# A change to a kernel

A Trainium2 kernel in Tile. Each change is traced through the code before it is run; then its result is given, and at the end why.

## The inputs

From the reference program:

~~~python
kernel_name = 'mk_decoder_preln_d2_seqx_r8_2d64e8'
~~~

The reference program's inputs, by name, type and shape:

~~~text
x: float32 [32, 64, 128]
ctx_512: float32 [32, 64, 64]
itok_BxS2xS_0_7: int32 [32, 64, 64]
L0_attn_wq: float32 [128, 128]
L0_attn_bq: float32 [128]
L0_attn_wk: float32 [128, 128]
L0_attn_bk: float32 [128]
L0_attn_wv: float32 [128, 128]
L0_attn_bv: float32 [128]
L0_attn_wo: float32 [128, 128]
L0_attn_bo: float32 [128]
L0_xattn_Wq: float32 [128, 1024]
L0_xattn_Wk: float32 [64, 1024]
L0_xattn_Wv: float32 [64, 1024]
L0_xattn_Wo: float32 [1024, 128]
L0_xattn_bo: float32 [128]
L0_ffn_W1: float32 [128, 32]
L0_ffn_b1: float32 [32]
L0_ffn_W2: float32 [32, 8]
L0_ffn_b2: float32 [8]
L0_ffn_Wa: float32 [8, 128, 512]
L0_ffn_Wb: float32 [8, 512, 128]
L1_attn_Wq: float32 [128, 128]
L1_attn_Wk: float32 [128, 128]
L1_attn_Wv: float32 [128, 128]
L1_attn_Wo: float32 [128, 128]
L1_attn_norm_w: float32 [16]
L1_xattn_proj_in: float32 [8, 256, 128]
L1_xattn_proj_out: float32 [8, 128, 256]
L1_ffn_Wr: float32 [128, 16]
L1_ffn_br: float32 [16]
L1_ffn_W1: float32 [16, 128, 512]
L1_ffn_W3: float32 [16, 128, 512]
L1_ffn_W2: float32 [16, 512, 128]
L1_ffn_gamma: float32 [16, 128]
L1_ffn_beta: float32 [16, 128]
~~~

## The kernel

This version passes the check below. Parts that the changes do not touch are left out, as marked.

~~~python
from contextlib import ExitStack
import concourse.bass as bass
import concourse.tile as tile
from concourse import mybir
from concourse.masks import make_identity
from concourse._compat import with_exitstack
F32 = mybir.dt.float32
I32 = mybir.dt.int32
U32 = mybir.dt.uint32
AF = mybir.ActivationFunctionType
ALU = mybir.AluOpType
AX = mybir.AxisListType
PSUM = bass.MemoryType.PSUM
P = 128
D = 128
B, S = 32, 64
T = B * S
NG = 4
GT = 4
NT = NG * GT
GN = GT * P
EPS = 1e-5
@with_exitstack
def decoder_kernel(ctx: ExitStack, tc: tile.TileContext, a: dict, out: bass.AP):
    nc = tc.nc
    V, A, G, PE = nc.vector, nc.scalar, nc.gpsimd, nc.tensor
    const = ctx.enter_context(tc.tile_pool(name="const", bufs=1))
    small = ctx.enter_context(tc.tile_pool(name="small", bufs=3))
    act = ctx.enter_context(tc.tile_pool(name="act", bufs=2))
    ps1 = ctx.enter_context(tc.tile_pool(name="ps1", bufs=4, space=PSUM))
    ps2 = ctx.enter_context(tc.tile_pool(name="ps2", bufs=2, space=PSUM))
    def bank():
        return ps1.tile([P, 512], F32, tag="b1", name="b1")
    def bank2():
        return ps2.tile([P, 1024], F32, tag="b2", name="b2")
    def v3(ap, n):
        return ap.rearrange("p (a b) -> p a b", a=n)
    def load(name, shape, src, eng=None):
        t = const.tile(shape, F32, tag=name, name=name)
        (eng or nc.sync).dma_start(t, src)
        return t
    def column(name):
        ap = a[name]
        return load(name, [ap.shape[0], 1], ap.unsqueeze(1))
    def bcast(name, eng=None):
        ap = a[name]
        return load(name, [P, ap.shape[0]], ap.partition_broadcast(P), eng)
    x = []
    for g in range(NG):
        xg = const.tile([P, GT, D], F32, tag=f"x{g}", name=f"x{g}")
# ... lines 51 to 71 left out
    gate_w = load(
        "gate_w", [P, NT, 64], a["ctx_sk"].rearrange("(t p) k -> p t k", p=P)
    )
    gate_i = const.tile([P, NT, 64], I32, tag="gate_i", name="gate_i")
# ... lines 76 to 79 left out
    ident = const.tile([P, P], F32, tag="ident", name="ident")
    make_identity(nc, ident)
    nhalf = const.tile([P, 32], F32, tag="nhalf", name="nhalf")
    G.memset(nhalf, -0.5)
    def keep(ap, pattern, base, mult, op=ALU.is_ge):
        G.affine_select(
            out=ap, in_=ap, compare_op=op, fill=0.0, base=base,
            pattern=pattern, channel_multiplier=mult,
        )
    def block_mask(name, nblk, width, size):
        m = const.tile([P, nblk, width], F32, tag=name, name=name)
        G.memset(m, 1.0)
        keep(m, [[-size, nblk], [0, width]], 0, 1)
        keep(m, [[size, nblk], [0, width]], size - 1, -1)
        return m
# ... lines 95 to 97 left out
    causal = const.tile([P, P], F32, tag="causal", name="causal")
# ... lines 99 to 101 left out
    def before(n):
        m = const.tile([P, n, n], F32, tag=f"before{n}", name=f"before{n}")
        G.memset(m, 1.0)
        keep(m, [[1, n], [-1, n]], 0, 0, ALU.is_gt)
        return m
    before8 = before(8)
    def rsqrt(dst, src, n, scale=1.0):
        G.tensor_scalar(dst, src, scale, EPS, ALU.mult, ALU.add)
        G.tensor_tensor(dst, dst, nhalf[:, :n], ALU.pow)
    def moments(src):
        st = small.tile([P, GT, 6], F32, tag="st", name="st")
        mv = small.tile([P, GT, 2], F32, tag="mv", name="mv")
        for t in range(GT):
            V.bn_stats(st[:, t, :], src[:, t, :])
        for t in range(GT):
            V.bn_aggr(mv[:, t, :], st[:, t, :])
        rs = small.tile([P, GT], F32, tag="rs", name="rs")
        rsqrt(rs, mv[:, :, 1], GT)
        return mv, rs
    def normalised(g):
        mv, rs = moments(x[g])
        xn = act.tile([P, GT, D], F32, tag="xn", name="xn")
        for t in range(GT):
            V.tensor_scalar(
                xn[:, t, :], x[g][:, t, :], mv[:, t, 0:1], rs[:, t : t + 1],
                ALU.subtract, ALU.mult,
            )
        return xn
    def turned(xn, xT=None):
        pt = bank()
        for t in range(GT):
            PE.transpose(pt[:, t * P : (t + 1) * P], xn[:, t, :], ident)
        if xT is None:
            xT = act.tile([P, GN], F32, tag="xT", name="xT", bufs=3)
        A.copy(xT, pt)
        return xT
    def layernorm(g):
        xn = normalised(g)
        return xn, turned(xn)
    background = []
    def advance():
        while background:
            if next(background[0], StopIteration) is StopIteration:
                background.pop(0)
            else:
                return
    def over_tiles(ap, n=GT):
        return ap.unsqueeze(1).to_broadcast([P, n, ap.shape[1]])
    def add_to_x(g, psum):
        V.tensor_tensor(x[g], v3(psum, GT), x[g], ALU.add)
    def softmax_numerator(lg, n, e):
        mx = small.tile([P, n], F32, tag=f"mx{e}", name="mx")
        V.tensor_reduce(mx, lg, AX.X, ALU.max)
        V.tensor_tensor(
            lg, lg, mx.unsqueeze(2).to_broadcast([P, n, e]), ALU.subtract
        )
        A.activation(lg, lg, AF.Exp)
    def top_weights(w, p, n, e, k, below):
# ... lines 160 to 162 left out
        rank = act.tile(shape, F32, tag="rank", name="rank", bufs=1)
        eq = act.tile(shape, F32, tag="eq", name="eq", bufs=1)
        V.tensor_tensor(rank, other, own, ALU.is_gt)
        V.tensor_tensor(eq, other, own, ALU.is_equal)
        V.tensor_tensor(eq, eq, below.unsqueeze(1).to_broadcast(shape), ALU.mult)
        V.tensor_tensor(rank, rank, eq, ALU.add)
        rk = small.tile([P, n, e], F32, tag=f"rk{e}", name="rk")
        V.tensor_reduce(rk, rank, AX.X, ALU.add)
        V.scalar_tensor_tensor(w, rk, k - 0.5, p, ALU.is_lt, ALU.mult)
        tot = small.tile([P, n], F32, tag=f"tot{e}", name="tot")
# ... lines 173 to 176 left out
    def l0_attn():
        with tc.tile_pool(name="la", bufs=2) as la:
            def fm(dst, e, r):
                V.scalar_tensor_tensor(dst, e, 1.0, r, ALU.min, ALU.add)
            def project(g):
                _, xT = layernorm(g)
                G.tensor_tensor(x[g], x[g], over_tiles(l0_bo), ALU.add)
                pq = bank()
                PE.matmul(pq, l0_wq, xT, start=True, stop=True)
                pkv = bank2()
                for t in range(GT):
                    PE.matmul(
                        pkv[:, t * 256 : (t + 1) * 256],
                        xT[:, t * P : (t + 1) * P], l0_wkv, start=True, stop=True,
                    )
                kvb = la.tile([P, GT, 256], F32, tag="kvb", name="kvb")
                V.tensor_tensor(kvb, v3(pkv, GT), over_tiles(l0_bkv), ALU.add)
                qe = la.tile([P, GN], F32, tag="qe", name="qe")
                A.activation(qe, pq, AF.Exp, bias=l0_bq)
                qr = la.tile([P, GN], F32, tag="qr", name="qr")
                A.activation(qr, pq, AF.Relu, bias=l0_bq)
                ke = la.tile([P, GT, D], F32, tag="ke", name="ke")
                A.activation(ke, kvb[:, :, 0:D], AF.Exp)
                kr = la.tile([P, GT, D], F32, tag="kr", name="kr")
                G.tensor_scalar(kr, kvb[:, :, 0:D], 0.0, None, ALU.max)
                va = la.tile([P, GT, D + 1], F32, tag="va0", name="va0")
                G.memset(va[:, :, D : D + 1], 1.0)
                A.copy(va[:, :, 0:D], kvb[:, :, D : 2 * D])
                kf = la.tile([P, GT, D], F32, tag="kf", name="kf")
                fm(kf, ke, kr)
                qf = la.tile([P, GN], F32, tag="qf", name="qf")
                fm(qf, qe, qr)
                return qf, kf, va
            def summed(qf, kf, va):
                kvm = []
                for j in range(2):
# ... lines 213 to 219 left out
                    m = la.tile([P, GT, D + 16], F32, tag=f"kvm{j}", name=f"kvm{j}")
# ... lines 221 to 229 left out
            def attend(g, qf, kvm):
# ... lines 231 to 238 left out
                z = la.tile([P, GT, 16], F32, tag="z", name="z")
                V.tensor_scalar(z, po[:, :, D : D + 16], 1e-6, None, ALU.add)
                V.reciprocal(z, z)
                o = la.tile([P, GT, 16, 8], F32, tag="o0", name="o0")
# ... lines 243 to 248 left out
            def project_out(g, o):
# ... lines 250 to 255 left out
                oT = la.tile([P, GN], F32, tag="oT", name="oT")
# ... lines 257 to 277 left out
    def x0_load(pool):
# ... lines 279 to 283 left out
        ):
            raw0[name] = pool.tile(shape, F32, tag=f"x0_{name}", name=f"x0_{name}")
# ... lines 286 to 291 left out
    def x0_products():
        with tc.tile_pool(name="xp", bufs=1) as xp:
            x0_wq, x0_wk, x0_wv, x0_wo = (raw0[n] for n in ("wq", "wk", "wv", "wo"))
            wqT = xp.tile([P, 8, D], F32, tag="wqT", name="wqT")
            wkT = xp.tile([P, 8, 64], F32, tag="wkT", name="wkT")
            wvT = xp.tile([P, 8, 64], F32, tag="wvT", name="wvT")
# ... lines 298 to 329 left out
    def x0_context(n):
        for h in range(2 * n, 2 * n + 2):
            pt = bank()
            for i in range(4):
                PE.transpose(pt[:, i * P : (i + 1) * P], ctx_km[:, 4 * h + i, :], ident)
            (A.copy if h % 2 else V.tensor_copy)(ctx_mk[:, 4 * h : 4 * h + 4, :], v3(pt, 4))
    def l0_xattn():
        with tc.tile_pool(name="xa", bufs=2) as xa:
            def project(g):
                _, xT = layernorm(g)
                G.tensor_tensor(x[g], x[g], over_tiles(x0_bo), ALU.add)
                qT = xa.tile([P, 8, GN], F32, tag="qT", name="qT")
                for c in range(8):
                    pq = bank()
                    PE.matmul(
                        pq, x0_a[:, c].rearrange("p r k -> p (r k)"), xT, start=True, stop=True
                    )
                    (V.tensor_copy if c % 4 == 3 else A.copy)(qT[:, c, :], pq)
                return qT
            def scores(i, qT):
# ... lines 350 to 359 left out
                mx = small.tile([P, 16], F32, tag="smx", name="smx")
                V.tensor_reduce(mx, ps3, AX.X, ALU.max)
                e = xa.tile([P, 16, 64], F32, tag="e", name="e", bufs=4)
# ... lines 363 to 366 left out
                sm = small.tile([P, 16], F32, tag="ssm", name="ssm")
# ... lines 368 to 373 left out
            def values(i, pr):
                pT = xa.tile([P, 8, P], F32, tag="pT", name="pT")
                uT = xa.tile([P, 8, P], F32, tag="uT", name="uT")
# ... lines 377 to 381 left out
                for j in range(2):
# ... lines 383 to 385 left out
                    if j:
                        V.tensor_copy(uT[:, :, n], pu)
                    else:
                        A.copy(uT[:, :, n], pu)
                py = bank()
# ... lines 391 to 394 left out
            qTs, held = {0: project(0)}, {}
            for i in range(NT + 2):
                if i < NT:
                    if i % GT == 1 and i // GT + 1 < NG:
                        qTs[i // GT + 1] = project(i // GT + 1)
# ... lines 400 to 406 left out
    def down(h, w, nf):
        py = v3(bank(), GT)
        for t in range(GT):
            for c in range(nf):
                PE.matmul(
                    py[:, t, :], h[:, c, t * P : (t + 1) * P], w[:, c, :],
                    start=c == 0, stop=c == nf - 1,
                )
        return py
    def weighted_add(g, py, w, e):
        for t in range(GT):
            xt = x[g][:, t, :]
            i = g * GT + t
            V.scalar_tensor_tensor(
                xt, py[:, t, :], w[:, i, e : e + 1], xt, ALU.mult, ALU.add
            )
    gate = const.tile([P, NT, 8], F32, tag="gate", name="gate")
    RB = B // 2
    ZB = 3
    ZN = (3 * RB - 8) // ZB + 8
    ZS = ZN * ZB
    ET = mybir.EngineType
    IN_RANGE = "made on the chip from sums of zeros and ones"
    zp_pool = tc.tile_pool(name="zp", bufs=2)
    zp = zp_pool.__enter__()
    zx, zacc, ztab, zidx, zzone = [], [], [], [], []
    for r in range(2):
        for lst, shape, dt, name in (
            (zx, [P, (RB + 1) * S], F32, "zx"), (zacc, [P, (RB + 1) * S], F32, "zacc"),
            (ztab, [P, ZS], F32, "ztab"), (zidx, [1, ZS], I32, "zidx"),
            (zzone, [1, ZN], I32, "zzone"),
        ):
            lst.append(zp.tile(shape, dt, tag=f"{name}{r}", name=f"{name}{r}", bufs=1))
    in_zone = zp.tile([P, P], F32, tag="in_zone", name="in_zone", bufs=1)
    ahead = zp.tile([P, P], F32, tag="ahead", name="ahead", bufs=1)
    zones_before = zp.tile([P, P], F32, tag="zones_before", name="zones_before", bufs=1)
    places = zp.tile([P, ZS], F32, tag="places", name="places", bufs=1)
    zsteps = zp.tile([P, 6], F32, tag="zsteps", name="zsteps", bufs=1)
    of_pair = zp.tile([P, 2], F32, tag="of_pair", name="of_pair", bufs=1)
    pooled = zp.tile([P, B], F32, tag="pooled", name="pooled", bufs=1)
    xw_pool = tc.tile_pool(name="xw", bufs=1)
    xw = xw_pool.__enter__()
    x0_a = xw.tile([P, 8, 2, 64], F32, tag="x0_a", name="x0_a")
    x0_m = xw.tile([P, 8, D], F32, tag="x0_m", name="x0_m")
    ctx_km = xw.tile([P, B, P], F32, tag="ctx_km", name="ctx_km")
    ctx_mk = xw.tile([P, B, P], F32, tag="ctx_mk", name="ctx_mk")
    zone_routed = set()
    def zone_constants():
        exact = dict(allow_small_or_imprecise_dtypes=True)
        blocks16 = [[-16, 8], [0, 16]]
        G.memset(in_zone, 1.0)
# ... lines 458 to 460 left out
        G.tensor_copy(ahead, in_zone)
        keep(ahead, [[1, P]], 0, -1, ALU.is_gt)
        G.memset(zones_before, ZB / 16.0)
        keep(zones_before.rearrange("p (z b) -> p z b", z=8), [[16, 8], [0, 16]], -1, -1)
        G.iota(places, pattern=[[1, ZS]], base=0, channel_multiplier=0, **exact)
        G.iota(zsteps, pattern=[[ZB, 6]], base=0, channel_multiplier=0, **exact)
        z8 = zp.tile([P, 8], F32, tag="z8", name="z8", bufs=1)
        G.iota(z8, pattern=[[1, 8]], base=0, channel_multiplier=0, **exact)
        V.tensor_tensor(z8, z8, hm8.rearrange("p e o -> p (e o)"), ALU.mult)
        V.tensor_reduce(of_pair[:, 1:2], z8, AX.X, ALU.add)
        G.iota(of_pair[:, 0:1], pattern=[[0, 1]], base=-RB, channel_multiplier=1, **exact)
        V.scalar_tensor_tensor(
            of_pair[:, 0:1], of_pair[:, 1:2], -16.0, of_pair[:, 0:1], ALU.mult, ALU.add
# ... lines 474 to 477 left out
    def zone_in(g):
        r, c = divmod(g, 2)
        xn = normalised(g)
        yield
        xT = turned(xn, zx[r][:, c * GN : (c + 1) * GN])
        G.tensor_tensor(x[g], x[g], xn, ALU.add)
        V.tensor_reduce(pooled[:, 8 * g : 8 * g + 8], v3(xT, 8), AX.X, ALU.add)
        if c == 1:
            yield from zone_route(r)
    def zone_route(r):
# ... lines 488 to 492 left out
        h = small.tile([32, RB], F32, tag="rh", name="rh")
        A.activation(h, ph[0:32, 0:RB], AF.Tanh, bias=f0_b1, scale=1.0 / S)
        hr = zp.tile([32, 8, RB], F32, tag="rhr", name="rhr")
# ... lines 496 to 499 left out
        lg = zp.tile([P, 1, 8], F32, tag="lg8", name="lg8")
        V.tensor_tensor(lg[:, 0, :], pl[:, 0:8], f0_b2, ALU.add)
        softmax_numerator(lg, 1, 8)
        w8 = zp.tile([P, 1, 8], F32, tag="w8", name="w8")
        rk = top_weights(w8, lg, 1, 8, 3, before8)
        own = hm8.rearrange("p e o -> p (e o)")
        t8 = zp.tile([P, 2, 8], F32, tag="t8", name="t8")
        V.scalar_tensor_tensor(t8[:, 0, :], rk[:, 0, :], 2.5, own, ALU.is_lt, ALU.mult)
        V.tensor_tensor(t8[:, 1, :], w8[:, 0, :], own, ALU.mult)
        sw = zp.tile([P, 2], F32, tag="sw", name="sw")
        V.tensor_reduce(sw, t8, AX.X, ALU.add)
        wrep = zp.tile([P, P], F32, tag="wrep", name="wrep")
# ... lines 512 to 515 left out
        n = zp.tile([P, 1], F32, tag="zn", name="zn")
        V.tensor_copy(n, pn[:, 0:1])
        over = zp.tile([P, 6], F32, tag="zover", name="zover")
        V.tensor_scalar(over, zsteps, n, None, ALU.is_lt)
        nb = zp.tile([P, 1], F32, tag="znb", name="znb")
        V.tensor_reduce(nb, over, AX.X, ALU.add)
# ... lines 522 to 525 left out
        slot = zp.tile([P, 1], F32, tag="zslot", name="zslot")
        V.tensor_copy(slot, pslot[:, 0:1])
        at = zp.tile([P, ZS], F32, tag="zat", name="zat")
# ... lines 529 to 533 left out
        V.tensor_copy(zzone[r], pt[0:1, 128 : 128 + ZS].rearrange("p (k b) -> p k b", b=ZB)[:, :, 0])
        V.tensor_scalar(zidx[r], pt[0:1, 0:ZS], float(RB), None, ALU.add)
        pw = bank()
        PE.matmul(pw[:, 0:ZS], wrep, at, start=True, stop=True)
        V.tensor_copy(ztab[r], pw[:, 0:ZS])
        zone_routed.add(r)
    def l0_ffn():
        with tc.tile_pool(name="f0", bufs=2) as f0:
            gi = f0.tile([P, NT * 64], F32, tag="gi", name="gi", bufs=1)
            G.tensor_copy(gi, gate_i.rearrange("p t k -> p (t k)"))
            def gate_of(e):
                m = f0.tile([P, NT, 64], F32, tag="gm", name="gm")
                V.scalar_tensor_tensor(
                    m.rearrange("p t k -> p (t k)"), gi, float(e),
                    gate_w.rearrange("p t k -> p (t k)"), ALU.is_equal, ALU.mult,
                )
                V.tensor_reduce(gate[:, :, e], m, AX.X, ALU.add)
            def load_weights(r, k):
                z = nc.sync.value_load(zzone[r][0:1, k : k + 1], min_val=0, max_val=7)
                wa = zp.tile([D, 512], F32, tag="wa", name="wa", bufs=3)
                nc.sync.dma_start(
                    wa, a["L0_ffn_Wa"][bass.ds(z, 1)].rearrange("o d f -> (o d) f")
                )
                wb = zp.tile([P, 4, D], F32, tag="wb", name="wb", bufs=3)
                nc.sync.dma_start(
                    wb, a["L0_ffn_Wb"][bass.ds(z, 1)].rearrange("o (c p) d -> p (o c) d", p=P)
                )
                return wa, wb
            def columns(r, k, engine):
                _, v = nc.values_load_multi_w_load_instructions(
                    zidx[r][0:1, ZB * k : ZB * k + ZB], engines=[engine], min_val=0,
                    max_val=RB, skip_runtime_bounds_check_because=IN_RANGE,
                )
                return [bass.ds(i * S, S) for i in v]
            def first(r, k, wa, wb):
                xb = zp.tile([P, ZB, S], F32, tag="xb", name="xb", bufs=3)
                for i, c in enumerate(columns(r, k, ET.Pool)):
                    G.tensor_copy(xb[:, i, :], zx[r][:, c])
                ph = v3(bank2(), 4)
                for c in range(4):
                    PE.matmul(
                        ph[:, c, 0 : ZB * S], wa[:, c * P : (c + 1) * P],
                        xb.rearrange("p i n -> p (i n)"), start=True, stop=True,
                    )
                h = zp.tile([P, 4, ZB * S], F32, tag="zh", name="zh")
                A.activation(h, ph[:, :, 0 : ZB * S], AF.Gelu_apprx_tanh)
                return h
            def second(r, k, h, wa, wb):
                py = bank()[:, 0 : ZB * S]
                for c in range(4):
                    PE.matmul(py, wb[:, c, :], h[:, c, :], start=c == 0, stop=c == 3)
                for i, c in enumerate(columns(r, k, ET.DVE)):
                    to = zacc[r][:, c]
                    p = ZB * k + i
                    V.scalar_tensor_tensor(
                        to, py[:, i * S : (i + 1) * S], ztab[r][:, p : p + 1], to,
                        ALU.mult, ALU.add,
                    )
            def add_round(r):
                for g in range(2 * r, 2 * r + 2):
                    pt = bank()
                    for t in range(GT):
                        c = ((g % 2) * GT + t) * P
                        PE.transpose(pt[:, t * P : (t + 1) * P], zacc[r][:, c : c + P], ident)
                    add_to_x(g, pt)
            while 0 not in zone_routed:
                advance()
            work = [(r, k) for r in range(2) for k in range(ZN)]
            loaded = {i: load_weights(*work[i]) for i in range(2)}
            held = None
            for i, (r, k) in enumerate(work):
                if i + 2 < len(work):
                    while work[i + 2][0] not in zone_routed:
                        advance()
                    loaded[i + 2] = load_weights(*work[i + 2])
                w = loaded.pop(i)
                h = first(r, k, *w)
                if held is not None:
                    second(*held)
                    if held[1] == ZN - 1:
# ... lines 614 to 620 left out
    def l1_attn(following):
        with tc.tile_pool(name="lc", bufs=2) as lc:
            wo_n = lc.tile([D, D], F32, tag="wo_n", name="wo_n", bufs=1)
            V.tensor_scalar(wo_n, l1_woT, l1_nw, None, ALU.mult)
            def project(g):
                _, xT = layernorm(g)
                pq, pk, pv = bank(), bank(), bank()
                PE.matmul(pq, l1_wqT, xT, start=True, stop=True)
                PE.matmul(pk, l1_wkT, xT, start=True, stop=True)
                for t in range(GT):
                    c = slice(t * P, (t + 1) * P)
                    PE.matmul(pv[:, c], xT[:, c], l1_wvT, start=True, stop=True)
                qT = lc.tile([P, GN], F32, tag="qT3", name="qT3")
                A.copy(qT, pq)
                kT = lc.tile([P, GN], F32, tag="kT3", name="kT3")
                A.copy(kT, pk)
                va = lc.tile([P, GT, 8, 17], F32, tag="va", name="va")
# ... lines 638 to 641 left out
            def spread(t, qT):
                c = slice(t * P, (t + 1) * P)
                qx = lc.tile([P, 8, P], F32, tag="qx", name="qx")
                (G if t % 2 else V).tensor_tensor(
                    qx, over_tiles(qT[:, c], 8), hm8.to_broadcast([P, 8, P]), ALU.mult
                )
                return qx
            def score(t, qx, kT):
                c = slice(t * P, (t + 1) * P)
                ps = bank2()
                for h in range(2):
                    PE.matmul(
                        ps[:, h * 512 : (h + 1) * 512], kT[:, c],
                        qx[:, 4 * h : 4 * h + 4, :].rearrange("p h n -> p (h n)"),
                        start=True, stop=True,
                    )
                sT = lc.tile([P, 8, P], F32, tag="sT", name="sT")
                V.tensor_tensor(sT, v3(ps, 8), over_tiles(causal, 8), ALU.mult)
                return sT
            def attend(t, sT, va, on):
                po = v3(bank()[:, 0 : 8 * 17], 8)
                for h in range(8):
                    PE.matmul(po[:, h, :], sT[:, h, :], va[:, t, h, :], start=True, stop=True)
                dn = small.tile([P, 8], F32, tag="dn", name="dn")
                V.tensor_scalar(dn, po[:, :, 16], -1.0, 1.0, ALU.mult, ALU.max)
                V.tensor_tensor(dn, po[:, :, 16], dn, ALU.max)
                V.reciprocal(dn, dn)
                V.tensor_tensor(
                    on[:, t], po[:, :, 0:16], dn.unsqueeze(2).to_broadcast([P, 8, 16]),
                    ALU.mult,
                )
            def rmsnorm(on):
                on3 = on.rearrange("p t h d -> p (t h) d")
                sq = lc.tile([P, 32, 16], F32, tag="sq", name="sq")
                G.tensor_tensor(sq, on3, on3, ALU.mult)
                ss = small.tile([P, 32], F32, tag="ss", name="ss")
                V.tensor_reduce(ss, sq, AX.X, ALU.add)
                rsqrt(ss, ss, 32, 1.0 / 16)
                G.tensor_tensor(on3, on3, ss.unsqueeze(2).to_broadcast([P, 32, 16]), ALU.mult)
            def project_out(g, on):
# ... lines 682 to 684 left out
                        pt[:, t * P : (t + 1) * P],
                        on[:, t].rearrange("p h d -> p (h d)"), ident,
                    )
                oT = lc.tile([P, GN], F32, tag="oT3", name="oT3")
                A.copy(oT, pt)
                py = bank()
                for t in range(GT):
                    c = slice(t * P, (t + 1) * P)
                    PE.matmul(py[:, c], oT[:, c], wo_n, start=True, stop=True)
                add_to_x(g, py)
            groups, spreads, scored = {}, {}, {}
            for i in range(NT + 5):
                g, t = divmod(i, GT)
                if i < NT:
                    if t == 0:
                        on = lc.tile([P, GT, 8, 16], F32, tag="on", name="on", bufs=3)
                        groups[g] = (*project(g), on)
                    spreads[i] = spread(t, groups[g][0])
                if 0 <= i - 1 < NT:
                    g, t = divmod(i - 1, GT)
                    scored[i - 1] = score(t, spreads.pop(i - 1), groups[g][1])
                if 0 <= i - 2 < NT:
                    g, t = divmod(i - 2, GT)
                    attend(t, scored.pop(i - 2), *groups[g][2:])
                    if t == GT - 1:
                        rmsnorm(groups[g][3])
                if i >= 8 and i % GT == 0:
                    project_out(i // GT - 2, groups[i // GT - 2][3])
                if i == 13 or 16 <= i < NT + 4:
                    next(following)
    def x1_load(x1):
        wi = x1.tile([D, 8, 256], F32, tag="wi", name="wi", bufs=1)
        wo = x1.tile([P, 8, 2, D], F32, tag="wo", name="wo", bufs=1)
        for e in range(8):
            nc.sync.dma_start(wi[:, e, :], a["pinT"][e])
            nc.sync.dma_start(wo[:, e], a["poutT"][e].rearrange("(c p) d -> p c d", p=P))
        return wi, wo
    def l1_xattn(x1, wi, wo, finished):
        xTs = {}
        def first(e, g):
            h = x1.tile([P, 2, GN], F32, tag="h", name="h")
            for c in range(2):
                ph = bank()
                PE.matmul(
                    ph, wi[:, e, c * P : (c + 1) * P], xTs[g], start=True, stop=True
                )
                A.activation(h[:, c, :], ph, AF.Relu)
            return h
        def second(e, g, h):
            weighted_add(g, down(h, wo[:, e], 2), gate, e)
            if e == 7:
                background.append(finished(g))
        held = None
        xn = normalised(0)
        yield
        xTs[0] = turned(xn)
        for g in range(NG):
            for e in range(8):
                if e == (4 if g == 0 else 0) and g + 1 < NG:
                    xn = normalised(g + 1)
                if e == (6 if g == 0 else 2) and g + 1 < NG:
                    xTs[g + 1] = turned(xn)
                h = first(e, g)
                if held is not None:
                    second(*held)
                advance()
                held = (e, g, h)
                yield
        second(*held)
        while background:
            advance()
    E5 = 16
    CAP = T
    NB = (2 * T - E5) // P + E5
    RW = D + 2
    SPARE = 2 * T
    dram = ctx.enter_context(
        tc.tile_pool(name="dram", bufs=1, space=bass.MemoryType.DRAM)
    )
    rows = dram.tile([E5 * CAP + NB * P, RW], F32, tag="rows", name="rows")
    ybuf = dram.tile([2 * T + NB * P, D], F32, tag="ybuf", name="ybuf")
    sync_data = mybir.DependencyInfo(
        mybir.DependencyClass.Sync, mybir.DependencyReason.DATA
    )
    def raw(i):
        return getattr(i, "ins", i)
    def behind(i, others):
        for o in others:
            tc.add_manual_dep(raw(i), raw(o).name, sync_data, reason="reads its rows")
    def apart(i, key):
        tc.declare_no_dep(raw(i), group=key, reason="distinct rows")
        tc.add_to_no_dep_group(key, raw(i))
    w16 = const.tile([P, NT, E5], F32, tag="w16", name="w16")
    given = const.tile([P, E5], F32, tag="given", name="given")
    empty = const.tile([P, RW], F32, tag="empty", name="empty")
    iota16 = const.tile([P, E5], F32, tag="iota16", name="iota16")
    dest = const.tile([P, NT, 2], F32, tag="dest", name="dest")
    before_p = const.tile([P, P], F32, tag="before_p", name="before_p")
    ones_p = const.tile([P, P], F32, tag="ones_p", name="ones_p")
    steps = const.tile([P, E5], F32, tag="steps", name="steps")
    blocks = const.tile([1, NB], F32, tag="blocks", name="blocks")
    filled, scattered = [], []
    def l1_ffn_constants():
        G.memset(empty, 0.0)
        G.iota(
            empty[:, D : D + 1], pattern=[[0, 1]], base=SPARE, channel_multiplier=1,
            allow_small_or_imprecise_dtypes=True,
        )
        exact = dict(allow_small_or_imprecise_dtypes=True)
        G.iota(iota16, pattern=[[1, E5]], base=0, channel_multiplier=0, **exact)
        G.iota(given, pattern=[[CAP, E5]], base=0, channel_multiplier=0, **exact)
        G.iota(steps, pattern=[[P, E5]], base=0, channel_multiplier=0, **exact)
        G.iota(blocks, pattern=[[1, NB]], base=0, channel_multiplier=0, **exact)
        G.iota(dest, pattern=[[P, NT], [T, 2]], base=0, channel_multiplier=1, **exact)
        G.memset(ones_p, 1.0)
        G.memset(before_p, 1.0)
        keep(before_p, [[1, P]], 0, -1, ALU.is_gt)
        n = rows.shape[0] // P
        for j in range(0, n, 64):
            m = min(64, n - j)
            filled.append(
                nc.sync.dma_start(
                    rows[j * P : (j + m) * P, :].rearrange("(j p) d -> p j d", p=P),
                    empty.unsqueeze(1).to_broadcast([P, m, RW]),
                )
            )
    def route(g):
        xn = normalised(g)
        yield
        xT = turned(xn)
        yield
        pl = bank()
        for t in range(GT):
            PE.matmul(
                pl[:, 16 * t : 16 * t + 16], xT[:, t * P : (t + 1) * P], f1_wr,
                start=True, stop=True,
            )
        lg = f1.tile([P, GT, E5], F32, tag="lg16", name="lg16")
        V.tensor_tensor(lg, v3(pl[:, 0 : 16 * GT], GT), over_tiles(f1_br), ALU.add)
        softmax_numerator(lg, GT, E5)
        top = f1.tile([P, GT, 8], F32, tag="top", name="top")
        at = f1.tile([P, GT, 8], U32, tag="at", name="at")
        for t in range(GT):
            V.max(top[:, t, :], lg[:, t, :])
            V.max_index(at[:, t, :], top[:, t, :], lg[:, t, :])
        atf = f1.tile([P, GT, 2], F32, tag="atf", name="atf")
        V.tensor_copy(atf, at[:, :, 0:2])
        m = f1.tile([P, 2, GT, E5], F32, tag="m", name="m")
        for k in range(2):
            V.tensor_tensor(
                m[:, k], over_tiles(iota16),
                atf[:, :, k].unsqueeze(2).to_broadcast([P, GT, E5]), ALU.is_equal,
            )
        both = f1.tile([P, GT, E5], F32, tag="both", name="both")
        V.tensor_tensor(both, m[:, 0], m[:, 1], ALU.add)
        yield
        pp = bank()
        flat = both.rearrange("p t e -> p (t e)")
        PE.matmul(pp[:, 0:64], before_p, flat, start=True, stop=True)
        PE.matmul(pp[:, 64:128], ones_p, flat, start=True, stop=True)
        rank = f1.tile([P, GT, E5], F32, tag="rank16", name="rank16")
        for t in range(GT):
            V.tensor_tensor(rank[:, t, :], pp[:, 16 * t : 16 * t + 16], given, ALU.add)
            V.tensor_tensor(given, pp[:, 64 + 16 * t : 80 + 16 * t], given, ALU.add)
        slot = f1.tile([P, GT, 2], F32, tag="slot", name="slot")
        picked = f1.tile([P, 2, GT, E5], F32, tag="picked", name="picked")
        for k in range(2):
            V.tensor_tensor(picked[:, k], rank, m[:, k], ALU.mult)
            V.tensor_reduce(slot[:, :, k], picked[:, k], AX.X, ALU.add)
        sloti = f1.tile([P, GT, 2], I32, tag="sloti", name="sloti")
        V.tensor_copy(sloti, slot)
        tot = small.tile([P, GT], F32, tag="tot16", name="tot16")
        V.tensor_tensor(tot, top[:, :, 0], top[:, :, 1], ALU.add)
        V.reciprocal(tot, tot)
        xr = f1.tile([P, GT, 2, RW], F32, tag="xr", name="xr")
        tok = slice(g * GT, (g + 1) * GT)
        for k in range(2):
            A.copy(xr[:, :, k, 0:D], xn)
        V.tensor_copy(xr[:, :, :, D], dest[:, tok, :])
        V.tensor_tensor(
            xr[:, :, :, D + 1], top[:, :, 0:2], tot.unsqueeze(2).to_broadcast([P, GT, 2]),
            ALU.mult,
        )
        for t in range(GT):
            for k in range(2):
                i = G.indirect_dma_start(
                    out=rows, out_offset=bass.IndirectOffsetOnAxis(ap=sloti[:, t, k : k + 1], axis=0),
                    in_=xr[:, t, k, :], in_offset=None,
                )
                apart(i, "rows")
                behind(i, filled)
                scattered.append(i)
        wg = w16[:, tok, :]
        for k in range(2):
            V.tensor_tensor(
                m[:, k], m[:, k],
                xr[:, :, k, D + 1].unsqueeze(2).to_broadcast([P, GT, E5]), ALU.mult,
            )
        V.tensor_tensor(wg, m[:, 0], m[:, 1], ALU.add)
    def add_betas(g):
        wg = w16[:, g * GT : (g + 1) * GT, :]
        pw = bank()
        for t in range(GT):
            PE.transpose(pw[0:16, t * P : (t + 1) * P], wg[:, t, :], ident)
        wT = f1.tile([16, GN], F32, tag="wT", name="wT")
        A.copy(wT, pw[0:16, :])
        pb = bank()
        for t in range(GT):
            c = slice(t * P, (t + 1) * P)
            PE.matmul(pb[:, c], wT[:, c], f1_beta, start=True, stop=True)
        add_to_x(g, pb)
    def block_table():
        n = f1.tile([1, E5], F32, tag="n", name="n", bufs=1)
        V.scalar_tensor_tensor(n, iota16[0:1], float(-CAP), given[0:1], ALU.mult, ALU.add)
        over = f1.tile([1, E5, E5], F32, tag="over", name="over", bufs=1)
        V.tensor_tensor(
            over, n.unsqueeze(2).to_broadcast([1, E5, E5]),
            steps[0:1].unsqueeze(1).to_broadcast([1, E5, E5]), ALU.is_gt,
        )
        nb = f1.tile([1, E5], F32, tag="nb", name="nb", bufs=1)
        V.tensor_reduce(nb, over, AX.X, ALU.add)
        end = f1.tile([1, E5], F32, tag="end", name="end", bufs=1)
        V.tensor_tensor_scan(end, ones_p[0:1, 0:E5], nb, 0.0, ALU.mult, ALU.add)
        past = f1.tile([1, NB, E5], F32, tag="past", name="past", bufs=1)
        V.tensor_tensor(
            past, blocks.unsqueeze(2).to_broadcast([1, NB, E5]),
            end.unsqueeze(1).to_broadcast([1, NB, E5]), ALU.is_ge,
        )
        tab = f1.tile([1, 2, NB], F32, tag="tab", name="tab", bufs=1)
        V.tensor_reduce(tab[:, 0, :], past, AX.X, ALU.add)
        V.tensor_tensor(past, past, nb.unsqueeze(1).to_broadcast([1, NB, E5]), ALU.mult)
        start = f1.tile([1, NB], F32, tag="start", name="start", bufs=1)
        V.tensor_reduce(start, past, AX.X, ALU.add)
        V.tensor_tensor(start, blocks, start, ALU.subtract)
        V.scalar_tensor_tensor(
            tab[:, 1, :], tab[:, 0, :], float(CAP // P), start, ALU.mult, ALU.add
        )
        V.tensor_scalar(tab[:, 0, :], tab[:, 0, :], float(E5 - 1), None, ALU.min)
        tabi = f1.tile([1, 2, NB], I32, tag="tabi", name="tabi", bufs=1)
        V.tensor_copy(tabi, tab)
        return tabi
    def f2_load(f2):
        w2 = f2.tile([P, E5 * 512], F32, tag="w2", name="w2", bufs=1)
        for e in range(0, E5, 4):
            nc.sync.dma_start(
                w2[:, e * 512 : (e + 4) * 512].rearrange("p (e c d) -> p e c d", e=4, c=4),
                a["L1_ffn_W2"][e : e + 4].rearrange("e (c p) d -> p e c d", p=P),
            )
        gamma = f2.tile([P, E5 * D], F32, tag="gamma", name="gamma", bufs=1)
        nc.sync.dma_start(gamma, a["gamma_row"].partition_broadcast(P))
        return w2, gamma
    def l1_ffn(f2, w2, gamma):
        tabi = block_table()
        written = []
        def load_block(b):
            e = nc.sync.value_load(tabi[0:1, 0, b : b + 1], min_val=0, max_val=E5 - 1)
            r = nc.sync.value_load(
                tabi[0:1, 1, b : b + 1], min_val=0, max_val=rows.shape[0] // P - 1
            )
            xb = f2.tile([P, RW], F32, tag="xb", name="xb", bufs=7)
            behind(nc.sync.dma_start(xb, rows[bass.ds(r * P, P), :]), scattered)
            w1 = f2.tile([D, 512], F32, tag="w1", name="w1", bufs=4)
            nc.sync.dma_start(w1, a["L1_ffn_W1"][bass.ds(e, 1)].rearrange("o d f -> (o d) f"))
            w3 = f2.tile([D, 512], F32, tag="w3", name="w3", bufs=4)
            nc.sync.dma_start(w3, a["L1_ffn_W3"][bass.ds(e, 1)].rearrange("o d f -> (o d) f"))
            return xb, w1, w3
        def expert_of(b, engine):
            _, v = nc.values_load_multi_w_load_instructions(
                tabi[0:1, 0, b : b + 1], engines=[engine], min_val=0, max_val=E5 - 1,
                skip_runtime_bounds_check_because=IN_RANGE,
            )
            return v[0]
        def first(b, xb, w1, w3):
            pt = bank()
            PE.transpose(pt[:, 0:P], xb[:, 0:D], ident)
            xT = f2.tile([P, P], F32, tag="xTb", name="xTb")
            A.copy(xT, pt[:, 0:P])
            ph = bank2()
            for c in range(4):
                cols = slice(c * P, (c + 1) * P)
                PE.matmul(ph[:, cols], w1[:, cols], xT, start=True, stop=True)
            for c in range(4):
                cols = slice(c * P, (c + 1) * P)
                PE.matmul(
                    ph[:, 512 + c * P : 512 + (c + 1) * P], w3[:, cols], xT,
                    start=True, stop=True,
                )
            h = f2.tile([P, 512], F32, tag="h5", name="h5")
            A.activation(h, ph[:, 0:512], AF.Silu)
            V.tensor_tensor(h, ph[:, 512:1024], h, ALU.mult)
            return h
        def second(b, h, xb, w1, w3):
            py = bank()[:, 0:D]
            e = expert_of(b, ET.PE)
            for c in range(4):
                PE.matmul(
                    py, h[:, c * P : (c + 1) * P], w2[:, bass.ds(e * 512 + c * P, P)],
                    start=c == 0, stop=c == 3,
                )
            st = small.tile([P, 6], F32, tag="st5", name="st5")
            mv = small.tile([P, 2], F32, tag="mv5", name="mv5")
            V.bn_stats(st, py)
            V.bn_aggr(mv, st)
            rs = small.tile([P, 1], F32, tag="rs5", name="rs5")
            rsqrt(rs, mv[:, 1:2], 1)
            G.tensor_tensor(rs, rs, xb[:, D + 1 : D + 2], ALU.mult)
            y = f2.tile([P, D], F32, tag="y5", name="y5", bufs=6)
            e = expert_of(b, ET.DVE)
            V.scalar_tensor_tensor(
                y, py, mv[:, 0:1], gamma[:, bass.ds(e * D, D)], ALU.subtract, ALU.mult
            )
            V.tensor_scalar(y, y, rs, None, ALU.mult)
            to = small.tile([P, 1], F32, tag="to", name="to", bufs=6)
            V.tensor_scalar(
                to, xb[:, D : D + 1], SPARE - 0.5, float(b * P), ALU.is_gt, ALU.mult
            )
            toi = small.tile([P, 1], I32, tag="toi", name="toi", bufs=6)
            V.tensor_tensor(toi, to, xb[:, D : D + 1], ALU.add)
            i = G.indirect_dma_start(
                out=ybuf, out_offset=bass.IndirectOffsetOnAxis(ap=toi, axis=0), in_=y,
                in_offset=None,
            )
            apart(i, "ybuf")
            written.append(i)
        held = None
        loaded = {b: load_block(b) for b in range(3)}
        for b in range(NB):
            if b + 3 < NB:
                loaded[b + 3] = load_block(b + 3)
            now = loaded.pop(b)
            h = first(b, *now)
            if held is not None:
                second(*held)
            held = (b, h, *now)
            if b < NG:
                add_betas(b)
        second(*held)
        for g in range(NG):
            for k in range(2):
                y = f2.tile([P, GT, D], F32, tag=f"yk{k}", name=f"yk{k}")
                n = k * T + g * GN
                behind(
                    nc.sync.dma_start(
                        y, ybuf[n : n + GN, :].rearrange("(t p) d -> p t d", p=P)
                    ),
                    written,
                )
                V.tensor_tensor(x[g], x[g], y, ALU.add)
            nc.sync.dma_start(
                out[g * GN : (g + 1) * GN, :].rearrange("(t p) d -> p t d", p=P), x[g]
            )
    with tc.tile_pool(name="xraw", bufs=1) as xraw:
        x0_load(xraw)
        l1_ffn_constants()
        zone_constants()
        l0_attn()
    l0_xattn()
    xw_pool.__exit__(None, None, None)
    l0_ffn()
    zp_pool.__exit__(None, None, None)
    with (
        tc.tile_pool(name="f1", bufs=2) as f1,
        tc.tile_pool(name="f2", bufs=2) as f2,
    ):
        with tc.tile_pool(name="x1", bufs=2) as x1:
            following = l1_xattn(x1, *x1_load(x1), route)
            shared = f2_load(f2)
            l1_attn(following)
            for _ in following:
                pass
        l1_ffn(f2, *shared)
_RAW = [
    "L0_attn_wq", "L0_attn_bq", "L0_attn_wo", "L0_attn_bo",
    "L0_xattn_Wq", "L0_xattn_Wk", "L0_xattn_Wv", "L0_xattn_Wo", "L0_xattn_bo",
    "L0_ffn_W1", "L0_ffn_b1", "L0_ffn_W2", "L0_ffn_b2", "L0_ffn_Wa", "L0_ffn_Wb",
    "L1_ffn_Wr", "L1_ffn_br", "L1_ffn_W1", "L1_ffn_W3", "L1_ffn_W2", "L1_ffn_beta",
]
def kernel(**inputs):
    import numpy as np
    import concourse.bacc as bacc
    from concourse.bass_utils import run_bass_kernel_spmd
    i = {k: np.asarray(v) for k, v in inputs.items()}
    ctx_ = i["ctx_512"]
    arrays = {k: i[k] for k in _RAW}
    arrays.update(
        x=i["x"].reshape(T, D),
        wkv=np.concatenate([i["L0_attn_wk"], i["L0_attn_wv"]], axis=1),
        bkv=np.concatenate([i["L0_attn_bk"], i["L0_attn_bv"]]),
        ctxT=ctx_.transpose(2, 0, 1).reshape(64, T),
        ctx_sk=ctx_.transpose(0, 2, 1).reshape(T, 64),
        itok_sk=i["itok_BxS2xS_0_7"].transpose(0, 2, 1).reshape(T, 64),
        L1_wqT=i["L1_attn_Wq"].T,
        L1_wkT=i["L1_attn_Wk"].T,
        L1_wvT=i["L1_attn_Wv"].T,
        L1_woT=i["L1_attn_Wo"].T,
        L1_nw=np.tile(i["L1_attn_norm_w"], 8).reshape(D, 1),
        pinT=i["L1_xattn_proj_in"].transpose(0, 2, 1),
        poutT=i["L1_xattn_proj_out"].transpose(0, 2, 1),
        gamma_row=i["L1_ffn_gamma"].reshape(16 * D),
    )
    arrays = {f"in_{k}": np.ascontiguousarray(v) for k, v in arrays.items()}
    nc = bacc.Bacc("TRN2", target_bir_lowering=False, num_devices=1)
    aps = {
        k[3:]: nc.dram_tensor(k, v.shape, mybir.dt.from_np(v.dtype), kind="ExternalInput").ap()
        for k, v in arrays.items()
    }
    out = nc.dram_tensor("out_dram", (T, D), F32, kind="ExternalOutput").ap()
# ... lines 1092 to 1096 left out
~~~

## The check

Each version is built for the chip and then run in the instruction-level simulator with its race detector on. The run must end, and the outputs must be finite and agree with the reference within bounds. A version can fail by a data race, a semaphore race, a deadlock, NaN or inf, wrong values, a read of memory that it has not written, or a refusal by the build. The simulator fills memory that was never written with NaN and refuses most reads of bytes that still belong to an earlier tile. Tile gives a tile its slot at its first write; tiles of one tag take their slots in the order in which the code first writes them, while other ready work may be reordered; a deadlock over slots is found when the kernel is built.

## Change 1, to the kernel above

~~~diff
--- before.py
+++ after.py
@@ -762,7 +762,7 @@
         tc.tile_pool(name="dram", bufs=1, space=bass.MemoryType.DRAM)
     )
     rows = dram.tile([E5 * CAP + NB * P, RW], F32, tag="rows", name="rows")
-    ybuf = dram.tile([2 * T + NB * P, D], F32, tag="ybuf", name="ybuf")
+    ybuf = dram.tile([2 * T + P, D], F32, tag="ybuf", name="ybuf")
     sync_data = mybir.DependencyInfo(
         mybir.DependencyClass.Sync, mybir.DependencyReason.DATA
     )
@@ -778,7 +778,7 @@
     given = const.tile([P, E5], F32, tag="given", name="given")
     empty = const.tile([P, RW], F32, tag="empty", name="empty")
     iota16 = const.tile([P, E5], F32, tag="iota16", name="iota16")
-    dest = const.tile([P, NT, 2], F32, tag="dest", name="dest")
+    dest = const.tile([P, NT, 2], I32, tag="dest", name="dest")
     before_p = const.tile([P, P], F32, tag="before_p", name="before_p")
     ones_p = const.tile([P, P], F32, tag="ones_p", name="ones_p")
     steps = const.tile([P, E5], F32, tag="steps", name="steps")
@@ -787,15 +787,15 @@
     def l1_ffn_constants():
         G.memset(empty, 0.0)
         G.iota(
-            empty[:, D : D + 1], pattern=[[0, 1]], base=SPARE, channel_multiplier=1,
-            allow_small_or_imprecise_dtypes=True,
+            empty[:, D : D + 1].bitcast(I32), pattern=[[0, 1]], base=SPARE,
+            channel_multiplier=1,
         )
         exact = dict(allow_small_or_imprecise_dtypes=True)
         G.iota(iota16, pattern=[[1, E5]], base=0, channel_multiplier=0, **exact)
         G.iota(given, pattern=[[CAP, E5]], base=0, channel_multiplier=0, **exact)
         G.iota(steps, pattern=[[P, E5]], base=0, channel_multiplier=0, **exact)
         G.iota(blocks, pattern=[[1, NB]], base=0, channel_multiplier=0, **exact)
-        G.iota(dest, pattern=[[P, NT], [T, 2]], base=0, channel_multiplier=1, **exact)
+        G.iota(dest, pattern=[[P, NT], [T, 2]], base=0, channel_multiplier=1)
         G.memset(ones_p, 1.0)
         G.memset(before_p, 1.0)
         keep(before_p, [[1, P]], 0, -1, ALU.is_gt)
@@ -860,7 +860,7 @@
         tok = slice(g * GT, (g + 1) * GT)
         for k in range(2):
             A.copy(xr[:, :, k, 0:D], xn)
-        V.tensor_copy(xr[:, :, :, D], dest[:, tok, :])
+        V.tensor_copy(xr[:, :, :, D].bitcast(I32), dest[:, tok, :])
         V.tensor_tensor(
             xr[:, :, :, D + 1], top[:, :, 0:2], tot.unsqueeze(2).to_broadcast([P, GT, 2]),
             ALU.mult,
@@ -954,11 +954,13 @@
                 skip_runtime_bounds_check_because=IN_RANGE,
             )
             return v[0]
-        def first(b, xb, w1, w3):
+        def turned_rows(xb, w1, w3):
             pt = bank()
             PE.transpose(pt[:, 0:P], xb[:, 0:D], ident)
             xT = f2.tile([P, P], F32, tag="xTb", name="xTb")
             A.copy(xT, pt[:, 0:P])
+            return xT
+        def first(b, xT, xb, w1, w3):
             ph = bank2()
             for c in range(4):
                 cols = slice(c * P, (c + 1) * P)
@@ -994,15 +996,10 @@
                 y, py, mv[:, 0:1], gamma[:, bass.ds(e * D, D)], ALU.subtract, ALU.mult
             )
             V.tensor_scalar(y, y, rs, None, ALU.mult)
-            to = small.tile([P, 1], F32, tag="to", name="to", bufs=6)
-            V.tensor_scalar(
-                to, xb[:, D : D + 1], SPARE - 0.5, float(b * P), ALU.is_gt, ALU.mult
-            )
-            toi = small.tile([P, 1], I32, tag="toi", name="toi", bufs=6)
-            V.tensor_tensor(toi, to, xb[:, D : D + 1], ALU.add)
             i = G.indirect_dma_start(
-                out=ybuf, out_offset=bass.IndirectOffsetOnAxis(ap=toi, axis=0), in_=y,
-                in_offset=None,
+                out=ybuf,
+                out_offset=bass.IndirectOffsetOnAxis(ap=xb[:, D : D + 1].bitcast(I32), axis=0),
+                in_=y, in_offset=None,
             )
             apart(i, "ybuf")
             written.append(i)
@@ -1012,7 +1009,10 @@
             if b + 3 < NB:
                 loaded[b + 3] = load_block(b + 3)
             now = loaded.pop(b)
-            h = first(b, *now)
+            xT = xT_next if b else turned_rows(*now)
+            if b + 1 < NB:
+                xT_next = turned_rows(*loaded[b + 1])
+            h = first(b, xT, *now)
             if held is not None:
                 second(*held)
             held = (b, h, *now)
~~~

### Trace

1. Hunks, in order.
 - `ybuf` goes from `2*T + NB*P` to `2*T + P` rows.
 - `dest` becomes I32.
 - The spare index in `empty[:, D]` is written as I32 bits, and the `dest` iota loses its flag.
 - `route` copies `dest` into column D of `xr` as I32 bits.
 - `first` is split into `turned_rows` (one `bank()`, tag `xTb`) and the rest.
 - `to` and `toi` go. The scatter into `ybuf` takes its offsets straight from `xb[:, D:D+1].bitcast(I32)`.
 - The block loop makes the transposed rows of block b+1 ahead of `first(b)`.

2. Constants: T = 2048, so SPARE = 4096. NB = (4096 - 16)//128 + 16 = 31 + 16 = 47. `ybuf` was 4096 + 6016 = 10112 rows and is now 4224. `rows` keeps 16*2048 + 6016 = 38784 rows of 130 floats.

3. Are the integer bits carried intact from `empty` and `dest` to the offset? `G.memset(empty, 0.0)` writes all columns, then the iota writes column D with 4096 + p. The fill DMAs copy F32 to F32, so no cast occurs and bytes move as they are. `dest` holds t*128 + k*2048 + p, at most 4095. The `V.tensor_copy` is I32 to I32, and the VectorE page says integers are exact below 2^24, so the values survive even through fp32 compute. Column D+1 is still written as float. The load `nc.sync.dma_start(xb, rows[...])` moves bits again. The offset is I32 at byte 512 of a row, which is 4-byte aligned. This closes on the dtype agreement at both ends.

4. Does any float operation still read column D? `PE.transpose(pt[:, 0:P], xb[:, 0:D], ident)` stops at 127. `G.tensor_tensor(rs, rs, xb[:, D + 1 : D + 2], ALU.mult)` reads 129. The two removed DVE instructions were the only arithmetic on 128. No tiny-number flush can touch the index.

5. Are the offsets in bounds? The largest is 4096 + 127 = 4223 against 4224 rows. In bounds, with the last row just fitting.

6. Loop by hand. Before the loop, blocks 0, 1 and 2 are loaded. At b = 0: load 3, `turned_rows` of 0, then of 1, then `first(0)`. At b = 1: load 4, take `xT_next`, turn block 2, `first(1)`, `second(0)`. At b = 20: load 23, turn 21, `first(20)`, `second(19)`. At b = 46: no load, no turn, `first(46)`, `second(45)`, then `second(46)` after the loop. `loaded[b + 1]` always exists, since loads run three ahead and only b has been popped. The argument order `first(b, xT, xb, w1, w3)` matches `first(b, xT, *now)`.

7. Can slots deadlock? `xTb` takes the default bufs of 2 from `f2`. Turning b+1 reuses the slot of b-1, last read by `first(b-1)`, one trip earlier. The single `bank()` of the turn is freed by `A.copy(xT, pt[:, 0:P])`; ps1 has four slots. `w1` and `w3` have 4: loading b+3 reuses b-1, finished by `first(b-1)`. `xb` has 7: loading b+3 reuses b-4, whose last reader is now the scatter issued in `second(b-4)` during trip b-3. Every awaited reader precedes its writer in code order, so no cycle appears.

8. Is `xb` held until the scatter has read its offsets? The offset AP belongs to a tile, just as `toi` did, so Tile counts the access and the release follows the DMA. This closes with the tile's own access history.

9. Which rows do two scatters share? Before, `(xb[D] > SPARE - 0.5) * b*P + xb[D]` gave block b the rows 4096 + 128b + p. Now every empty slot in partition p of any block goes to row 4096 + p. Slots in all blocks: 47*128 = 6016. Real entries: 2*2048 = 4096. Empty slots: 1920, into 128 rows. Collisions are therefore certain whatever the routing: 15 writes per spare row on average.

10. Do colliding blocks fall close together? `tab[:, 0, :]` counts past experts, and blocks beyond the last expert get index 16, hence rows past 16*2048 that hold only fill. Each such block writes all of rows 4096 to 4223. With 16 experts at about 256 entries each, roughly 40 blocks are used and about seven at the end are wholly empty and consecutive. The exact count rests on data, but partial blocks add further overlaps: every partial block has partition 127 empty, hence row 4223.

11. Does anything order scatter b before scatter b+1? `apart(i, "ybuf")` does `declare_no_dep` with `reason="distinct rows"`, so Tile draws no write-after-write edge inside the group. `behind(..., written)` only orders the final reads. The slots of `y` (6) and `xb` (7) tie a scatter only to work several blocks later. Both DMAs are issued from GpSimd, and the Trainium skill's DMA page says that DMAs on one queue are not ordered in completion; only the full completion semaphore orders them. Neighbouring scatters into rows 4096 to 4223 are thus unordered writes.

12. Is the overlap harmless in value? Empty rows of `xb` are zero, so h, `py` and the weight are zero, and y comes out zero times a finite factor. The final reads cover `n = k*T + g*GN`, below 4096. Output numbers would not change. The race detector judges access and order, not value, so equal zeros do not close step 11.

13. Remaining: the scatter into `rows` is still to distinct slots, behind `filled`. `add_betas` is untouched. Removing the `to` and `toi` tags only frees space; `dest` keeps its size.

14. Weighing: the integer encoding, the early transposes and the slots hold. The one fault is the shared spare rows, whose no-dependency group rests on a distinctness the change removes. Its overlap is certain, and its ordering is missing for neighbouring blocks. The open point is whether the detector resolves indirect destinations row by row. The forecast is a data race on `ybuf` in DRAM, between scatters of blocks with empty slots.

Verdict before the run: it fails with a data race (chance of passing: 32 in 100).

### Result

The version failed with a data race.

~~~text
RaceCondition: Single-core race (core 0)
WRITE(ybuf_177) without proper synchronization with prior op WRITE(ybuf_177) that updates DMASW1_49 to 80, but this WRITE only waited on DMASW1_49 >= 64. Both are SDMA packets (numbered per (queue, engine) ring, over the whole run, in the order their producers registered them): prior is packet #33 on SWDGE queue 0 (qPoolDynamic) engine 14; current is packet #34 on SWDGE queue 0 (qPoolDynamic) engine 14: same ring (engine 14), but no packet from #33 up to (not including) #34 carries DMB or WB, and a bit on the later packet itself orders nothing before it. Remedy: DMB or WB on the earlier packet [cut]
Prior Instruction I-6164 :  PL DMACopy wait:S[DVE_49]>=1043 out=[dt.float32@ybuf_177_set:[[128, 4224], [1, 128]]] in=[dt.float32@y5_6156_set:[[128, 128], [1, 128]], dt.int32@xb_5935_set+128:[[130, 128], [1, 1]], R[Pool_last_index_6162]] queue=qPoolDynamic mode=Copy oob_is_err=True cce_op=AluOpType.bypass single_packet=False ant_dge_precooked=False  update:S[DMASW1_49]+=16
Current Instruction I-6242 :  PL DMACopy wait:S[DVE_49]>=1049 out=[dt.float32@ybuf_177_set:[[128, 4224], [1, 128]]] in=[dt.float32@y5_6234_set:[[128, 128], [1, 128]], dt.int32@xb_5959_set+128:[[130, 128], [1, 1]], R[Pool_last_index_6240]] queue=qPoolDynamic mode=Copy oob_is_err=True cce_op=AluOpType.bypass single_packet=False ant_dge_precooked=False  update:S[DMASW2_49]+=16
~~~

## Trying a fix

Steps 9 to 11 found this: I-6164 updates DMASW1_49 to 80, while I-6242 waited only for 64 before writing the same `ybuf_177`. Shared spare rows require completion ordering. Dropping `apart(i, "ybuf")` supplies it and keeps the small buffer and direct integer offsets.

~~~diff
--- before.py
+++ after.py
@@ -1002,5 +1002,4 @@
                 in_=y, in_offset=None,
             )
-            apart(i, "ybuf")
             written.append(i)
         held = None
~~~

Outside the no-dependency group, each scatter writes all of `ybuf` as far as Tile can tell, so Tile should make it wait for the previous scatter's completion; the 47 scatters form one chain in program order. No memory is added, and each wait points backward, so a slot cycle is unlikely. The residual risk is a second race, on `xb` offsets or the final reads, hidden so far, but those accesses stay tracked or use `behind`. Chance of passing: 86 in 100.

The patched version passed the check.

The run confirms that Tile's own tracking, once `apart(i, "ybuf")` is gone, orders the scatters well enough for the check; the patched version was not run on a chip. The race is cured with more order than needed: scatters of full blocks share no row, yet they wait too, so overlap between scatters is given up. All parts of the change stay. Distinct spare rows per block, with a longer `ybuf`, are the other place to mend.

## Why change 1 failed

The deciding rule, in the message and on the Trainium skill's DMA page, is that a shared ring alone does not order two writes. The message also names barrier bits as a remedy, but the page says that those are set inside the descriptor generators; what a kernel author has is a wait for the earlier scatter's full completion. `apart` withholds that wait on the ground of "distinct rows". Before the change the term `float(b * P)` and the longer buffer made that ground true.

On a chip the output would not suffer: the colliding rows start at 4096, and the final loads read only rows below 4096. That rests on the code; not run on a chip.

The trace in hindsight. The forecast was right. Steps 9 and 11 hold and decided it. Step 12 rightly refused to let unchanged values close the race. Step 14's doubt is settled: the kernel before the change passes with the same group and distinct rows, the changed one fails once rows are shared, and the patched version passes without the group.

To carry over. When a change alters the indices of scatters that a no-dependency declaration calls distinct, count the padding rows across all blocks as well as the real ones, because one spare row shared by two scatters that nothing orders is a race to the check, even if nobody reads it.
